# A change to a kernel

A Trainium2 kernel in raw Bass. Each change is traced through the code before it is run; then its result is given, and at the end why.

## The inputs

From the reference program:

~~~python
kernel_name = 'mk_metaformer_d1_conv_nchw256_r4_01f3b1'
~~~

The reference program's inputs, by name, type and shape:

~~~text
x: float32 [8, 64, 32, 32]
L0_conv_Wqkv: float32 [192, 64]
L0_conv_bqkv: float32 [192]
L0_conv_Wout: float32 [64, 64]
L0_conv_bout: float32 [64]
L0_ffn_Wr: float32 [64, 8]
L0_ffn_br: float32 [8]
L0_ffn_W1: float32 [8, 64, 128]
L0_ffn_b1: float32 [8, 128]
L0_ffn_W2: float32 [8, 128, 64]
L0_ffn_b2: float32 [8, 64]
L0_ffn_gamma: float32 [64]
L0_ffn_beta: float32 [64]
~~~

## The kernel

This version passes the check below. Parts that the changes do not touch are left out, as marked.

~~~python
from contextlib import ExitStack
import concourse.bass as bass
from concourse import mybir
from concourse.alu_op_type import AluOpType as ALU
F32 = mybir.dt.float32
F16 = mybir.dt.float16
BF16 = mybir.dt.bfloat16
U32 = mybir.dt.uint32
ACT = mybir.ActivationFunctionType
AX_X = mybir.AxisListType.X
P = 128
B, C, N = 8, 64, 1024
NP = B // 2
CH = N // P
G2 = 2 * CH
HALF = N // 2
HEADS = 8
D = C // HEADS
E, F = 8, 128
TOP = 2
RSQRT = 13.314428630185905
RS_A0, RS_A1, RS_A2, RS_A3 = -3.0727744284785232, 1.6324990948619877, 2.8033168883754556, 4.4108093219280375
CAPACITY = float(-(-(B * N * 5 // 4) // E))
# ... lines 24 to 38 left out
def build_program(nc, x_tok, x_cha, small, w12, consts, constb, out):
    with ExitStack() as ctx:
        def sb(name, shape, dt=F32):
            return ctx.enter_context(nc.sbuf_tensor(name, shape, dt))
        def sem(name):
            return ctx.enter_context(nc.semaphore(name))
# ... lines 45 to 48 left out
        XT = sb("XT", [P, NP, N])
        X = sb("X", [P, NP, N])
        T = sb("T", [P, NP, N])
        UT = sb("UT", [P, NP, CH, P + 2])
        U = sb("U", [P, NP, N])
        SQ = sb("SQ", [P, 2, N])
# ... lines 55 to 59 left out
        ZS, V, OUT = U, XT, XT
        w1f = SQ[:, 0, :]
# ... lines 62 to 71 left out
        p1s = sb("p1s", [P, 2, 2, C])
# ... lines 73 to 81 left out
        cbs = sb("cbs", [P, B])
# ... lines 83 to 86 left out
        r2 = sb("r2", [P, NP, G2])
# ... lines 88 to 90 left out
        R3 = sb("R3", [P, 2, 3, G2], BF16)
        RR = sb("RR", [3 * G2, 2, P], BF16)
        sw = sb("sw", [P, NP * P])
        wrbd = sb("wrbd", [P, 32])
# ... lines 95 to 101 stand in the diff
        rsm = sb("rsm", [P, 8, B])
        m8 = sb("m8", [P, B, 8])
        i8 = sb("i8", [P, B, 8], U32)
        wk = sb("wk", [P, B, TOP])
        w1g = sb("w1g", [P, 2, TOP, 2, 2, F], F16)
        w2g = sb("w2g", [P, 2, 2, TOP, C])
        iota = sb("iota", [P, E])
        i8f = sb("i8f", [P, TOP, B])
        hot = sb("hot", [P, TOP, B * E])
        hb = sb("hb", [P, 3, B * E])
        b1s = sb("b1s", [P, TOP, B])
        wz = sb("wz", [P, HALF], BF16)
# ... lines 114 to 117 left out
        def w(name, p0=0, p1=P):
            a, b = OFF_W[name]
            return wsm[p0:p1, a:b]
        def cf(name, p0=0, p1=P):
            a, b = OFF_C[name]
            return cst[p0:p1, a:b]
        def cb(name, p0=0, p1=P):
            a, b = OFF_B[name]
            return cstb[p0:p1, a:b]
        def moments(i):
            src = small_bank[0][:, 0:HALF].rearrange("p (g r) -> p g r", r=32)
# ... lines 129 to 137 left out
        pA = ctx.enter_context(nc.psum_tensor("pA", [P, N], F32))
        pB = ctx.enter_context(nc.psum_tensor("pB", [P, N], F32))
        pC = ctx.enter_context(nc.psum_tensor("pC", [P, N], F32))
        pS = ctx.enter_context(nc.psum_tensor("pS", [P, HALF], F32))
        pM = ctx.enter_context(nc.psum_tensor("pM", [P, HALF], F32))
        ut, tt = pA, pA
        cv = [[pC[:, 0:HALF], pC[:, HALF:N]], [pS[:, :], pB[:, HALF:N]]] * 2
        rb = [[pB[:, HALF:N], pA[:, HALF:N]], [pS[:, :], pM[:, :]], [pC[:, 0:HALF], pC[:, HALF:N]], [pS[:, :], pM[:, :]]]
# ... lines 146 to 154 left out
        ps_aw = pB[:, 0:HALF]
        ps_b1, ps_mt, ps_cb = ps_p1, ps_vb, [q[:, 388:392] for q in small_bank]
        ps_w1 = [pM[:, :], pB[:, HALF:N]]
        ps_w2 = [pC[:, 0:HALF // 2], pC[:, HALF:HALF + HALF // 2]]
        ps_st, ps_sc = pM, [pS, pB]
# ... lines 160 to 166 stand in the diff
        s_xh = [[sem(f"s_xh{p}{h}") for h in range(2)] for p in range(2)]
        s_x = [sem(f"s_x{p}") for p in range(NP)]
        s_ut = [sem(f"s_ut{p}") for p in range(NP)]
# ... lines 170 to 178 stand in the diff
        def split3(engine, link, b, n, src, done):
            to = slice(b, b + n)
            link(engine.tensor_copy(R3[:, to, 0, :], src))
            engine.tensor_tensor(rd[:, to, :], src, R3[:, to, 0, :], ALU.subtract)
            link(engine.tensor_tensor(R3[:, to, 1, :], src, R3[:, to, 0, :], ALU.subtract))
            engine.tensor_tensor(R3[:, to, 2, :], rd[:, to, :], R3[:, to, 1, :], ALU.subtract).then_inc(done, 1)
        def add_residual(engine, queue, p, h):
            queue.wait_ge(s["vv"], 2 * p + h + 1)
            queue.wait_ge(s["tbeta"], p + 1)
            cols = slice(h * HALF, (h + 1) * HALF)
            engine.tensor_tensor(OUT[:, p, cols], V[:, p, cols], T[:, p, cols], ALU.add).then_inc(s_fin[2 * p + h], 1)
        @block.sync
        def _(sp):
# ... lines 192 to 200 left out
            for b in range(2):
                cols = slice(b * HALF, (b + 1) * HALF)
                for half, src, done in ((0, HI, s["hi"]), (1, LO, s["lo"])):
                    sp.wait_ge(done, b + 1)
                    for h in range(2):
                        sp.dma_start(ST[half * C:(half + 1) * C, b, h * HALF:(h + 1) * HALF],
                                     src[h * C:(h + 1) * C, 0, cols]).then_inc(s_st[b], 16)
            for p in range(1, NP):
                for half, src, done in ((0, HI, s["hi"]), (1, LO, s["lo"])):
                    sp.wait_ge(done, 2 * p + 2)
                    for h in range(2):
                        sp.dma_start(ST[half * C:(half + 1) * C, 2 * p:2 * p + 2, h * HALF:(h + 1) * HALF],
                                     src[h * C:(h + 1) * C, p, :].rearrange("c (b n) -> c b n", b=2)
                                     ).then_inc(s_st[p + 1], 16)
# ... lines 215 to 221 stand in the diff
                sp.wait_ge(s_out[p], 64)
        @block.scalar
        def _(act):
            for p in range(2):
                act.dma_start(XT[:, p, HALF:N], x_tok[:, p, HALF:N]).then_inc(s_xh[p][1], 16)
            act.dma_start(cst[:, :], consts).then_inc(s_cst, 16)
            for part, done in ((0, s_w1), (1, s_w2)):
                for h in range(2):
                    act.dma_start(w12_sb[h * C:(h + 1) * C, part * HALF:(part + 1) * HALF],
                                  w12[part * C:(part + 1) * C, h * HALF:(h + 1) * HALF]).then_inc(done, 16)
            act.dma_start(cstb[:, :], constb).then_inc(s_cstb, 16)
            for p in range(NP):
                for b in range(2):
                    act.dma_start(X[C:P, p, b * HALF:(b + 1) * HALF],
                                  x_cha[b * C:(b + 1) * C, p, HALF:N]).then_inc(s_x[p], 16)
            def evac_gram(g):
                act.wait_ge(s["gram"], g + 1)
                nc.scalar.copy(Gs[:, g, :], ps_g[g]).then_inc(s["gs"], 1)
            def evac_u(p):
                act.wait_ge(s["tb"], p + 1)
                nc.scalar.copy(U[:, p, :], ut[:, :]).then_inc(s["u"], 1)
            def softmax_exp(g):
                act.wait_ge(s["sms"], g + 1)
# ... lines 245 to 247 left out
                last.then_inc(s["exs"], 1)
            def evac_b1(g):
                act.wait_ge(s["b1"], g + 1)
                nc.scalar.copy(B1s[:, g, :, :], ps_b1[g]).then_inc(s["b1s"], 1)
            def evac_mt(g):
                act.wait_ge(s["mt"], g + 1)
                nc.scalar.copy(MTs[:, 2 * g:2 * g + 2, :], ps_mt[g]).then_inc(s["mts"], 1)
            def split_w1(h):
                act.wait_ge(s["w1p"], h + 1)
                src = ps_w1[h].rearrange("p (e f) -> p e f", f=F)
                e = slice(h * E // 2, (h + 1) * E // 2)
                nc.scalar.mul(w1hl[:, e, 0, :], src, S_W).then_inc(s["w1h"], 1)
                nc.scalar.mul(w1f[:, h * HALF:(h + 1) * HALF], ps_w1[h], S_W).then_inc(s["w1f"], 1)
            def evac_scores(p):
                act.wait_ge(s["st"], p + 1)
                if p >= 2:
                    act.wait_ge(s["sc"], p - 1)
# ... lines 265 to 269 left out
            def square_t(p, b):
                act.wait_ge(s["t"], 2 * p + b + 1)
                cols = slice(b * HALF, (b + 1) * HALF)
                nc.scalar.activation(UF[:, p, cols], T[:, p, cols], ACT.Square).then_inc(s["sq2"], 1)
            def round_hi(p, b):
                act.wait_ge(s_uf[2 * p + b], 1)
                cols = slice(b * HALF, (b + 1) * HALF)
                nc.scalar.copy(HI[:, p, cols], UF[:, p, cols]).then_inc(s["hi"], 1)
            def add_beta(p):
                nc.scalar.activation(T[:, p, :], T[:, p, :], ACT.Identity, bias=w("beta")).then_inc(s["tbeta"], 1)
            act.wait_ge(s["wcp"], 1)
# ... lines 281 to 284 left out
            act.wait_ge(s["sqz"], 1)
            for h in range(2):
                nc.scalar.copy(wrbd[h * C:(h + 1) * C, h * E:(h + 1) * E],
                               ps_aw[h * C:(h + 1) * C, 3 * C:3 * C + E]).then_inc(s["wrd"], 1)
            nc.scalar.copy(wvc[:, :], ps_aw[:, 300:300 + C]).then_inc(s["wcv"], 1)
            act.wait_ge(s["bvz"], 1)
            act.wait_ge(s_wsm, 16)
            for b in range(2):
                nc.scalar.copy(bvbd[b * C:(b + 1) * C, b:b + 1], w("bv", b * C, (b + 1) * C)).then_inc(s["bvd"], 1)
# ... lines 294 to 309 left out
            for b in range(2):
                square_t(1, b)
            evac_scores(0)
            evac_scores(1)
# ... lines 314 to 330 stand in the diff
            def first_expert(k, b):
                act.wait_ge(s["top"], 1)
                return nc.scalar.value_load(i8[0:1, b, k:k + 1], min_val=0, max_val=E - 1)
            def square_last(b):
                act.wait_ge(s["mm2"], TOP * NP - 1 + b)
                cols = slice(b * HALF, (b + 1) * HALF)
                nc.scalar.activation(SQ[:, 1, cols], y_ps[:, cols], ACT.Square,
                                     bias=c2[:, B - 2 + b:B - 1 + b]).then_inc(s["sq3"], 1)
# ... lines 339 to 342 left out
            def evac_z_last():
                act.wait_ge(s["gc"], 1)
                nc.scalar.activation(ZS[:, NP - 1, HALF:N], y_ps[:, HALF:N], ACT.Identity, bias=gc2[:, :],
                                     scale=w("gamma")).then_inc(s["zs"], 1)
            def gelu_bias(p, k, b):
                if p == 0:
                    return w("b1T")[:, bass.ds(first_expert(k, b), 1)]
                act.wait_ge(s["b1d"], TOP)
                return b1s[:, k, 2 * p + b:2 * p + b + 1]
            def gelu(step, i):
                bias = gelu_bias(*unit(step, i))
                act.wait_ge(s["mm1"], 2 * step + i + 1)
                if step >= 2:
                    act.wait_ge(s["mm2"], step - 1)
                nc.scalar.activation(H[:, step % 2, i, :], h_ps[i][:, :], ACT.Gelu, bias=bias,
                                     scale=1.0 / (S_U * S_W)).then_inc(s["gelu"], 1)
            def square_z(p):
                act.wait_ge(s["mm2"], TOP * (p + 1))
                act.wait_ge(s["c2d"], 1)
                if p >= 2:
                    act.wait_ge(s["row3"], p - 1)
                for n, b in enumerate((1, 0)):
                    if n:
                        act.wait_ge(s["zs"], 2 * p + 1)
                    cols = slice(b * HALF, (b + 1) * HALF)
                    nc.scalar.activation(SQ[:, p % 2, cols], y_ps[:, cols], ACT.Square,
                                         bias=c2[:, 2 * p + b:2 * p + b + 1]).then_inc(s["sq3"], 1)
            def evac_rows3(p):
                act.wait_ge(s["row3"], p + 1)
# ... lines 372 to 402 stand in the diff
            def link(ins):
                count[0] += 1
                ins.then_inc(s["pool"], 1)
                pool.wait_ge(s["pool"], count[0])
            nc.gpsimd.memset(wz[:, :], 1.0).then_inc(s["wz"], 1)
            nc.gpsimd.memset(UT[:, :, :, 0:P + 2:P + 1], 1.0).then_inc(s["ones"], 1)
            nc.gpsimd.memset(bvbd[:, :], 0.0).then_inc(s["bvz"], 1)
            def low(p, b):
                pool.wait_ge(s["hi"], 2 * p + b + 1)
                cols = slice(b * HALF, (b + 1) * HALF)
                nc.gpsimd.tensor_tensor(LO[:, p, cols], UF[:, p, cols], HI[:, p, cols],
                                        ALU.subtract).then_inc(s["lo"], 1)
            def low_w1(h):
                pool.wait_ge(s["w1f"], h + 1)
                e = slice(h * E // 2, (h + 1) * E // 2)
                nc.gpsimd.tensor_tensor(w1hl[:, e, 1, :],
                                        w1f[:, h * HALF:(h + 1) * HALF].rearrange("p (e f) -> p e f", f=F),
                                        w1hl[:, e, 0, :], ALU.subtract).then_inc(s["w1l"], 1)
            def load_expert(p, k, b):
                return nc.gpsimd.value_load(i8[0:1, 2 * p + b, k:k + 1], min_val=0, max_val=E - 1)
            def gather_w1(p, k, b, expert):
                if p >= 2:
                    pool.wait_ge(s["mm1"], 2 * TOP * (p - 1))
                nc.gpsimd.tensor_copy(w1g[:, p % 2, k, b, :, :], w1hl[:, bass.ds(expert, 1), :, :]).then_inc(s["w1g"], 1)
            def load_experts(p):
                pool.wait_ge(s["top"], min(p + 1, 3))
# ... lines 429 to 433 left out
            def gather_w2(p, experts):
                if p >= 2:
                    pool.wait_ge(s["mm2"], TOP * (p - 1))
                for k in range(TOP):
                    for b in range(2):
                        nc.gpsimd.tensor_tensor(w2g[:, p % 2, b, k, :], w2c[:, bass.ds(experts[k][b] * C, C)],
                                                wk[:, 2 * p + b, k:k + 1].broadcast_to([P, C]),
                                                ALU.mult).then_inc(s["g2"], 1)
            def root_last(b):
                pool.wait_ge(s["mh"], 1)
                pool.wait_ge(s["red3"], NP + b)
                cols = slice(b * G2 // 2, (b + 1) * G2 // 2)
                nc.gpsimd.tensor_tensor(r3[:, NP - 1, cols], v3[:, NP - 1, cols],
                                        mhalf[:, 0:1].broadcast_to([P, G2 // 2]), ALU.pow).then_inc(s["pow3"], 1)
# ... lines 448 to 454 stand in the diff
            pool.wait_ge(s["sqz"], 2)
            pool.wait_ge(s["iota"], E)
            for h in range(2):
                nc.gpsimd.memset(wrbd[h * C:(h + 1) * C, 2 * E + h:2 * E + h + 1], C ** -0.5).then_inc(s["wrz"], 1)
# ... lines 459 to 467 stand in the diff
            low(0, 0)
            low(0, 1)
            pool.wait_ge(s["top"], 1)
            pool.wait_ge(s["w1h"], 2)
            pool.wait_ge(s["w1l"], 2)
            pool.wait_ge(s["w2v"], 2)
            experts = [[0, 0], [0, 0]]
            for b in range(2):
                experts[1][b] = load_expert(0, 1, b)
# ... lines 477 to 486 stand in the diff
                low(p, 0)
                low(p, 1)
            for p in range(NP):
# ... lines 490 to 504 left out
        def _(dve):
            count = [0]
            def link(ins, between=None):
                count[0] += 1
                ins.then_inc(s["dve"], 1)
                if between:
                    between()
                dve.wait_ge(s["dve"], count[0])
            def rsqrt(v, m, out, done, between=None, at=0):
# ... lines 514 to 524 left out
                nc.vector.scalar_tensor_tensor(out=out, in0=t, scalar=RS_A3, in1=y, op0=ALU.add,
                                               op1=ALU.mult).then_inc(done, 1)
# ... lines 527 to 534 left out
            def rstd1(p, n, between=None):
                cols = slice(p * G2, (p + n) * G2)
# ... lines 537 to 562 left out
            def att_scores(g):
                dve.wait_ge(s["s_ps"], g + 1)
                link(nc.vector.tensor_tensor(sm[:, g, :, :], vbs[:, g, 1, :, :], ps_s[g], ALU.add))
                nc.vector.tensor_reduce(nmx[:, g, :], sm[:, g, :, :], AX_X, ALU.max, negate=True).then_inc(s["sms"], 1)
            def att_probs(g):
                dve.wait_ge(s["exs"], g + 1)
                link(nc.vector.reciprocal(ssum[:, g, 1, :], ssum[:, g, 0, :]))
                nc.vector.tensor_tensor(A[:, g, :, :], Ex[:, g, :, :],
                                        ssum[:, g, 1, :].unsqueeze(2).broadcast_to([P, 2, C]),
                                        ALU.mult).then_inc(s["a_sb"], 1)
            def att_bias(g):
                dve.wait_ge(s["mts"], g + 1)
                nc.vector.tensor_tensor(cbs[:, 4 * g:4 * g + 4], w("bout").broadcast_to([P, 4]), ps_cb[g],
                                        ALU.add).then_inc(s["cbs"], 1)
            def residual1(p, batches=(0, 1)):
                dve.wait_ge(s["cbs"], p // 2 + 1)
                dve.wait_ge(s_x[p], 64)
                for b in batches:
                    cols, i = slice(b * HALF, (b + 1) * HALF), 2 * p + b
                    dve.wait_ge(s["conv"], i + 1)
                    nc.vector.scalar_tensor_tensor(out=T[:, p, cols], in0=cv[p][b], scalar=cbs[:, i:i + 1],
                                                   in1=X[:, p, cols], op0=ALU.add, op1=ALU.add).then_inc(s["t"], 1)
            def turned_stats(p, b):
                dve.wait_ge(s["tt"], 2 * (p - NP // 2) + b + 1)
# ... lines 587 to 589 left out
                last.then_inc(s["bt"], 1)
            def squared_stats():
                dve.wait_ge(s["sc"], 2)
                dve.wait_ge(s["msq"], 1)
                nc.vector.tensor_tensor(square_sums(bst2, 0, 2), moments(1), msq[:, :].rearrange("p (g h) -> p g h", h=2),
                                        ALU.subtract).then_inc(s["bt"], 1)
            def rstd2():
                dve.wait_ge(s["bt"], NP + 1)
                dve.wait_ge(s["pow1"], NP // 2)
                link(nc.vector.tensor_scalar(v2[:, :].rearrange("p (k h) -> p k h", h=2), square_sums(bst2, 0, NP),
                                             RSQRT / (C * S_U ** 2), RSQRT * EPS_T / S_U ** 2, ALU.mult, ALU.add))
                rsqrt(v2[:, :], NP * G2, r2[:, :, :].rearrange("p n k -> p (n k)"), s["pow2"])
# ... lines 602 to 618 stand in the diff
                dve.wait_ge(s["rb"], i + 1)
                cols = slice(b * HALF, (b + 1) * HALF)
                nc.vector.tensor_tensor(UF[:, p, cols], T[:, p, cols], rb[p][b], ALU.mult).then_inc(s_uf[i], 1)
            for p in range(2):
                for j in range(CH):
# ... lines 624 to 649 left out
            turned_stats(3, 0)
            squared_stats()
            turned_stats(3, 1)
# ... lines 653 to 678 stand in the diff
            def indices(i):
                return nc.vector.max_index(i8[:, i, :], m8[:, i, :], rout[:, 3, i * E:(i + 1) * E])
            largest(0)
            link(largest(1), lambda: (largest(2), largest(3)))
            indices(0)
            indices(1).then_inc(s["top"], 1)
            for i in range(4, B):
                last = largest(i)
            link(last)
# ... lines 688 to 694 stand in the diff
            link(nc.vector.reduce_sum(rsm[:, 0, :], be(rx[:, 1, 0:B * E]), AX_X))
            link(nc.vector.tensor_scalar(rsm[:, 1, :], rsm[:, 0, :], E / 2.0, None, ALU.subtract))
# ... lines 697 to 710 stand in the diff
            dve.wait_ge(s["top"], 3)
            dve.wait_ge(s["iota"], E)
            for k in range(TOP):
                last = nc.vector.tensor_copy(i8f[:, k, :], i8[:, :, k])
            link(last)
            for k in range(TOP):
                last = nc.vector.tensor_tensor(be(hot[:, k, :]), iota[:, :].unsqueeze(1).broadcast_to([P, B, E]),
# ... lines 718 to 723 left out
            for k in range(TOP):
                nc.vector.reduce_sum(b1s[:, k, :], be(hb[:, k, :]), AX_X).then_inc(s["b1d"], 1)
            dve.wait_ge(s["wkd"], 1)
            dve.wait_ge(s["b1d"], TOP)
            for k in range(TOP):
                last = nc.vector.tensor_tensor(be(hb[:, k, :]), be(hot[:, k, :]), over_e(wk[:, :, k]), ALU.mult)
            link(last)
            link(nc.vector.tensor_tensor(hb[:, 2, :], hb[:, 0, :], hb[:, 1, :], ALU.add))
# ... lines 732 to 739 stand in the diff
                dve.wait_ge(s["mm2"], TOP * (p + 1))
                for b in range(2):
                    if b:
                        dve.wait_ge(s["sq3"], 2 * p + 1)
                    cols, i = slice(b * HALF, (b + 1) * HALF), 2 * p + b
                    nc.vector.tensor_scalar(ZS[:, p, cols], y_ps[:, cols], c2[:, i:i + 1], w("gamma"),
                                            ALU.add, ALU.mult).then_inc(s["zs"], 1)
            def rstd3(p):
                dve.wait_ge(s["mom3"], p + 1)
                pm = moments_of(pM)
                nc.vector.tensor_scalar(by_half(v3[:, p, :]), pm[:, 0], RSQRT, RSQRT * EPS_T, ALU.mult,
                                        ALU.add).then_inc(s["red3"], 1)
                dve.wait_ge(s["red3"], p + 1)
                if p == 0:
                    dve.wait_ge(s["pow2"], 1)
                else:
                    dve.wait_ge(s["pow3"], p)
                rsqrt(v3[:, p, :], G2, r3[:, p, :], s["pow3"])
# ... lines 758 to 762 left out
            def scale_z(p, h):
                dve.wait_ge(s["rb3"], 2 * p + h + 1)
                cols = slice(h * HALF, (h + 1) * HALF)
                nc.vector.tensor_tensor(V[:, p, cols], ZS[:, p, cols], rb3[p][h], ALU.mult).then_inc(s["vv"], 1)
            def evac_z_first():
                dve.wait_ge(s["sq3"], 2 * NP - 1)
                nc.vector.tensor_scalar(ZS[:, NP - 1, 0:HALF], y_ps[:, 0:HALF], c2[:, B - 2:B - 1], w("gamma"),
                                        ALU.add, ALU.mult).then_inc(s["zs"], 1)
            def variance_last(b):
                dve.wait_ge(s["mom3"], NP + b)
                nc.vector.tensor_scalar(v3[:, NP - 1, b * G2 // 2:(b + 1) * G2 // 2].rearrange("p (q r) -> p q r", r=2),
                                        ps_last[b].rearrange("p (q r) -> p q r", r=32)[:, :, 0:2], 1.0, EPS_T,
# ... lines 775 to 784 stand in the diff
            scale_z(NP - 2, 0)
            scale_z(NP - 2, 1)
            variance_last(1)
            add_residual(nc.vector, dve, NP - 2, 0)
            add_residual(nc.vector, dve, NP - 2, 1)
            scale_z(NP - 1, 0)
# ... lines 791 to 794 left out
        def _(pe):
            mm = nc.tensor.matmul
            def half(ap, b):
                return ap[b * C:(b + 1) * C]
            def gram(p):
                g, l = p // 2, p % 2
                pe.wait_ge(s["ones"], 1)
# ... lines 802 to 807 left out
                if l:
                    last.then_inc(s["gram"], 1)
            def transpose_u(p):
# ... lines 811 to 814 left out
                    last = nc.tensor.transpose(ut[:, j * P:(j + 1) * P], UT[:, p, j, 1:P + 1], cf("ident"))
                last.then_inc(s["tb"], 1)
            def att_p1(g):
                pe.wait_ge(s["gs"], g + 1)
# ... lines 819 to 825 left out
                last.then_inc(s["p1"], 1)
# ... lines 827 to 852 left out
            def conv(p, b):
# ... lines 854 to 870 left out
                    last = nc.tensor.transpose(tt[:, j * P:(j + 1) * P], T[:, p, j * P:(j + 1) * P], cf("ident"))
                last.then_inc(s["tt"], 1)
            def scores(p):
# ... lines 874 to 884 left out
                if p >= NP // 2:
                    last.then_inc(s["st"], 1)
            def squares(p):
                pe.wait_ge(s["sq2"], 2 * p + 2)
# ... lines 889 to 892 left out
                last.then_inc(s["st"], 1)
            def turn_scores(p):
                pe.wait_ge(s["sr"], p + 1)
                pe.wait_ge(s["cbs"], p // 2 + 1)
                pe.wait_ge(s["mts"], p // 2 + 1)
# ... lines 898 to 901 left out
                    last = nc.tensor.transpose(ps_sc[p // 2][:, at:at + P], SR[:, p % 2, b * P:(b + 1) * P], cf("ident"))
                last.then_inc(s["sc"], 1)
# ... lines 904 to 910 left out
                    last = nc.tensor.transpose(bank[:, k * P:(k + 1) * P], rw[:, k * P:(k + 1) * P], cf("ident"))
                last.then_inc(done, 1)
            def turn(dst, l):
                return nc.tensor.transpose(dst, R3[:, l, :, :].rearrange("p k g -> p (k g)"), cb("identb"))
            def spread(dst, j0, n, p):
                for k in range(n):
                    j = j0 + k
                    last = mm(dst[:, k * P:(k + 1) * P], cb("sel")[0:3 * G2, j * P:(j + 1) * P],
                              RR[:, p % 2, :], start=True, stop=True)
                return last
            def spread2(p, b):
                pe.wait_ge(s["pow2"], 1)
                if p == 0:
# ... lines 924 to 930 stand in the diff
                else:
                    pe.wait_ge(s_uf[2 + b], 1)
                for k in range(CH // 2):
                    for h in range(2):
                        i = 2 * (b * CH // 2 + k) + h
# ... lines 936 to 953 stand in the diff
                    pe.wait_ge(s["vv"], min(2 * p + h, 2 * NP - 4))
                spread(rb3[p][h], h * CH // 2, CH // 2, p).then_inc(s["rb3"], 1)
            def centre_w1():
                pe.wait_ge(s_w1, 32)
                pe.wait_ge(s["wcv"], 1)
# ... lines 959 to 972 stand in the diff
                    mm(pM[:, :], wz[:, 0:P], wz[:, :], start=True, stop=True)
            warm_up(20)
            pe.wait_ge(s_cst, 16)
            pe.wait_ge(s_wsm, 16)
            mm(ps_aw[:, 0:3 * C + E], cf("cen2"), w("wT"), start=True, stop=True)
            mm(ps_aw[:, 260:260 + E], cf("cen2"), w("b2T"), start=True, stop=True)
# ... lines 979 to 981 left out
            last.then_inc(s["wcp"], 1)
# ... lines 983 to 1008 left out
            for b in range(2):
                conv(3, b)
# ... lines 1011 to 1013 left out
            turn_t(2, 1)
            turn_scores(0)
            turn_t(3, 0)
# ... lines 1017 to 1036 stand in the diff
                pe.wait_ge(s["top"], 1)
                expert = nc.tensor.value_load(i8[0:1, b, 0:1], min_val=0, max_val=E - 1)
                pe.wait_ge(s_st[b], 64)
                for a in range(2):
                    for h in range(2):
                        cols = slice(h * HALF, (h + 1) * HALF)
                        last = mm(h_ps[b][:, cols], w1hl[:, bass.ds(expert, 1), a, :], ST[:, b, cols],
                                  start=(a == 0), stop=(a == 1))
                last.then_inc(s["mm1"], 1)
            def up(step, i):
                p, k, b = unit(step, i)
                pe.wait_ge(s["w1g"], 2 * (TOP * p + k) + b - 1)
                pe.wait_ge(s["gelu"], 2 * (step - 1) + i + 1)
                for n, (a, src, done) in enumerate(((0, HI, s["hi"]), (1, HI, s["hi"]), (0, LO, s["lo"]))):
                    if k == 0 and n != 1:
                        pe.wait_ge(done, 2 * p + b + 1)
                    for h in range(2):
                        last = mm(h_ps[i][:, h * HALF:(h + 1) * HALF],
                                  w1g[h * C:(h + 1) * C, p % 2, k, b, a, :],
# ... lines 1056 to 1070 stand in the diff
            def down(step, i):
                p, k, b = unit(step, i)
                pe.wait_ge(s["gelu"], 2 * step + i + 1)
                pe.wait_ge(s["g2"], 2 * (TOP * p + k) + b + 1)
                for h in range(2):
                    last = mm(half(y_ps[:, b * HALF:(b + 1) * HALF], h), w2g[:, p % 2, b, k, :],
                              H[:, step % 2, i, h * HALF:(h + 1) * HALF],
# ... lines 1078 to 1080 left out
            def rows3(p):
# ... lines 1082 to 1084 left out
                else:
                    pe.wait_ge(s_uf[6], 1)
                    pe.wait_ge(s_uf[7], 1)
                moment_rows(pM, 0, SQ[:, p % 2, :]).then_inc(s["row3"], 1)
# ... lines 1089 to 1096 left out
            def rows_last(b):
# ... lines 1098 to 1100 left out
                for q in range(4):
                    last = mm(ps_last[b][32 * q:32 * (q + 1), :], cf("mean2"),
                              SQ[:, 1, b * HALF + q * P:b * HALF + (q + 1) * P], start=True, stop=True)
                last.then_inc(s["row3"], 1)
# ... lines 1105 to 1110 stand in the diff
                    for h in range(2):
                        i = b * G2 // 2 + 2 * k + h
                        last = mm(half(rb3[NP - 1][b][:, k * P:(k + 1) * P], h),
                                  r3[:, NP - 1, i:i + 1].broadcast_to([P, C]), cf("ident"), start=True, stop=True)
                last.then_inc(s["rb3"], 1)
# ... lines 1116 to 1124 stand in the diff
            for b in range(2):
                up(2, b)
            for b in range(2):
                spread2(3, b)
            for step in range(3, TOP * NP):
                q, odd = (step - 5) // TOP, step % TOP
# ... lines 1131 to 1145 left out
                if not odd and step >= 4:
                    turn3((step - 4) // TOP)
            down(TOP * NP - 1, 0)
            turn3(NP - 2)
            rows_last(0)
            down(TOP * NP - 1, 1)
            columns_last(0)
            spread3(NP - 2, 0)
# ... lines 1154 to 1160 stand in the diff
    import ml_dtypes
    import numpy as np
    import concourse.bacc as bacc
    from concourse.bass_utils import run_bass_kernel_spmd
# ... lines 1165 to 1196 left out
    sel = np.zeros((P, CH, P), np.float32)
# ... lines 1198 to 1214 left out
~~~

## The check

Each version is built for the chip and then run in the instruction-level simulator with its race detector on. The run must end, and the outputs must be finite and agree with the reference within bounds. A version can fail by a data race, a semaphore race, a deadlock, NaN or inf, wrong values, a read of memory that it has not written, or a refusal by the build. The simulator fills memory that was never written with NaN and refuses most reads of bytes that still belong to an earlier tile. The race detector takes semaphore waits and drains, with what follows from them, as order. Queue order serves between TensorE's matmuls and transposes, except in the row-tile case below; on another engine it does not order a compute instruction's write after an earlier compute instruction's read, whatever the distance. It also counts as data races, when nothing orders them, two engines on one PSUM bank and 32-partition quadrant, reads included; two matmuls from different row tiles of one tiling mode into one bank and quadrant; and two Pool instructions in which different Q7 cores both read or both write the same 16 partitions, the cores being counted from each operand's start partition. A wait on an engine's compute instruction covers its earlier compute instructions. Most reads of SBUF or PSUM bytes last written under another tensor's name are refused, padding included.

## Change 1, to the kernel above

~~~diff
--- before.py
+++ after.py
@@ -95,7 +95,8 @@
         sqbd = sb("sqbd", [P, 32])
         msq = sb("msq", [P, 2 * G2])
         SR = sb("SR", [P, 2, 2 * P])
-        brz = sb("brz", [P, 2 * P])
+        brz = sb("brz", [P, B * E])
+        ssw = sb("ssw", [P, B * E])
         ones_m = sb("ones_m", [P, P])
         rout = sb("rout", [P, 4, B * E])
         rx = sb("rx", [P, 2, (E + 1) * B])
@@ -160,7 +161,8 @@
         ps_rt3 = [pS[0:3 * G2, 0:P // 2].bitcast(BF16)] * (NP - 1)
         rb3 = [[pS[:, :], pS[:, :]]] * (NP - 2) + [[pS[:, :], pB[:, HALF:N]], [pA[:, 0:HALF], pA[:, HALF:N]]]
         ps_last = [pM[:, 0:P], pB[:, 0:P]]
-        ps_lg = [pM, pA[:, 0:HALF]]
+        ps_lg = pM[:, 0:B * E]
+        px = [pB[:, i * B * E:(i + 1) * B * E] for i in range(3)]
         s_cst, s_cstb, s_wsm, s_w1, s_w2 = sem("s_cst"), sem("s_cstb"), sem("s_wsm"), sem("s_w1"), sem("s_w2")
         s_uf = [sem(f"s_uf{i}") for i in range(B)]
         s_xt = [sem(f"s_xt{p}") for p in range(NP)]
@@ -170,9 +172,9 @@
         s_fin = [sem(f"s_fin{i}") for i in range(2 * NP)]
         s_st = [sem(f"s_st{p}") for p in range(NP + 1)]
         s_out = [sem(f"s_out{p}") for p in range(NP)]
-        names = ("ones wz iota onesm brzz brz wrz wrd w1f wcp wcv bvz bvd gram gs tb u p1 p1s s_ps sms exs a_sb b1 b1s mt mts "
-                 "cbs conv t mh gc sq2 sqz msq st sr w1p w1h w1l w2p w2v pow1 tt bt sc red2 pow2 rb hi lo lgm lg lr rexp1 rexp2 "
-                 "half_tanh rx1 rx2 rx3 wkd top w1g "
+        names = ("ones wz iota onesm brz wrz wrd w1f wcp wcv bvz bvd gram gs tb u p1 p1s s_ps sms exs a_sb b1 b1s mt mts "
+                 "cbs conv t mh gc sq2 sqz msq st sr w1p w1h w1l w2p w2v pow1 tt bt sc red2 pow2 rb hi lo lg rexp1 rexp2 "
+                 "ssw half_tanh rx1 rx2 rx3 wkd top w1g "
                  "g2 b1d c2d mm1 gelu mm2 zs sq3 row3 rw3 mom3 red3 pow3 s3 rt3 rr3 rb3 vv tbeta dve pool").split()
         s = {n: sem("s_" + n) for n in names}
         block = ctx.enter_context(nc.Block())
@@ -215,7 +217,7 @@
             for p in range(NP):
                 for b in range(2):
                     sp.wait_ge(s_fin[2 * p + b], 1)
-                    for h in range(2 if p < NP - 1 else 1):
+                    for h in range(2 if p < NP - 2 else 1):
                         sp.dma_start(out[b * C:(b + 1) * C, p, h * HALF:(h + 1) * HALF],
                                      OUT[h * C:(h + 1) * C, p, b * HALF:(b + 1) * HALF]).then_inc(s_out[p], 16)
             for p in range(NP):
@@ -314,17 +316,16 @@
             square_means()
             evac_scores(2)
             evac_scores(3)
-            round_hi(0, 0)
-            act.wait_ge(s["rx1"], 1)
-            nc.scalar.activation(rout[:, 2, :], rout[:, 1, :], ACT.Exp).then_inc(s["rexp1"], 1)
-            round_hi(0, 1)
             act.wait_ge(s["w2p"], 1)
             for h in range(2):
                 nc.scalar.copy(w2c[:, h * HALF // 2:(h + 1) * HALF // 2], ps_w2[h]).then_inc(s["w2v"], 1)
+            round_hi(0, 0)
+            act.wait_ge(s["rx1"], 1)
+            nc.scalar.activation(px[0], rout[:, 1, :], ACT.Exp).then_inc(s["rexp1"], 1)
+            round_hi(0, 1)
             nc.scalar.activation(gtab[:, :], w("bout"), ACT.Gelu)
             act.wait_ge(s["rx2"], 1)
             nc.scalar.activation(rx[:, 1, :], rx[:, 0, :], ACT.Tanh, scale=0.5).then_inc(s["rexp2"], 1)
-            round_hi(1, 0)
             def half_tanh():
                 act.wait_ge(s["rx3"], 1)
                 nc.scalar.activation(rsm[:, 7, :], rsm[:, 6, :], ACT.Tanh, scale=0.5).then_inc(s["half_tanh"], 1)
@@ -372,31 +373,39 @@
                 if p >= 2:
                     act.wait_ge(s["mom3"], p - 1)
                 nc.scalar.copy(RW[:, p % 2, 0:HALF // 2], pM[:, 0:HALF // 2]).then_inc(s["rw3"], 1)
-            for step in range(TOP * NP):
+            gelu(0, 0)
+            half_tanh()
+            gelu(0, 1)
+            gelu(1, 0)
+            round_hi(1, 0)
+            gelu(1, 1)
+            round_hi(1, 1)
+            for b in range(2):
+                round_hi(2, b)
+            square_z(0)
+            for i in range(2):
+                gelu(2, i)
+            for b in range(2):
+                round_hi(3, b)
+            for step in range(3, TOP * NP):
                 p, k = step // TOP, step % TOP
-                if k == 1 and p >= 1:
+                if k == 1 and p >= 2:
                     square_z(p - 1)
                 gelu(step, 0)
-                if k == 1 and p >= 1:
+                if k == 1:
                     evac_rows3(p - 1)
-                if step == 0:
-                    half_tanh()
                 gelu(step, 1)
-                if step == 0:
-                    round_hi(1, 1)
-                elif step + 1 < NP:
-                    for b in range(2):
-                        round_hi(step + 1, b)
-                if k == 1:
-                    add_beta(p)
+                if step != TOP * NP - 2:
+                    add_beta(min(step - 3, 3))
             for b in range(2):
                 square_last(b)
                 evac_rows_last(b)
             evac_z_last()
-            for b in range(2):
-                act.wait_ge(s_fin[2 * NP - 2 + b], 1)
-                act.dma_start(out[b * C:(b + 1) * C, NP - 1, HALF:N],
-                              OUT[C:P, NP - 1, b * HALF:(b + 1) * HALF]).then_inc(s_out[NP - 1], 16)
+            for p in range(NP - 2, NP):
+                for b in range(2):
+                    act.wait_ge(s_fin[2 * p + b], 1)
+                    act.dma_start(out[b * C:(b + 1) * C, p, HALF:N],
+                                  OUT[C:P, p, b * HALF:(b + 1) * HALF]).then_inc(s_out[p], 16)
         @block.gpsimd
         def _(pool):
             count = [0]
@@ -448,7 +457,6 @@
             nc.gpsimd.memset(wrbd[:, :], 0.0).then_inc(s["sqz"], 1)
             nc.gpsimd.memset(sqbd[:, :], 0.0).then_inc(s["sqz"], 1)
             nc.gpsimd.memset(mhalf[:, :], -0.5).then_inc(s["mh"], 1)
-            nc.gpsimd.memset(brz[:, :], 0.0).then_inc(s["brzz"], 1)
             nc.gpsimd.memset(ones_m[:, :], 1.0 / (S_U * N)).then_inc(s["onesm"], 1)
             for e in range(E):
                 nc.gpsimd.memset(iota[:, e:e + 1], float(e)).then_inc(s["iota"], 1)
@@ -459,9 +467,8 @@
                 nc.gpsimd.memset(sqbd[h * C:(h + 1) * C, 2 * E + 2 + h:2 * E + 3 + h], 1.0).then_inc(s["wrz"], 1)
                 pool.wait_ge(s["wrz"], 2 * h + 2)
             pool.wait_ge(s_wsm, 16)
-            pool.wait_ge(s["brzz"], 1)
-            nc.gpsimd.tensor_copy(brz[:, :].rearrange("p (b k e) -> p b k e", b=4, e=E)[:, :, 0, :],
-                                  w("br").unsqueeze(1).broadcast_to([P, 4, E])).then_inc(s["brz"], 1)
+            nc.gpsimd.tensor_copy(brz[:, :].rearrange("p (b e) -> p b e", e=E),
+                                  w("br").unsqueeze(1).broadcast_to([P, B, E])).then_inc(s["brz"], 1)
             pool.wait_ge(s["a_sb"], 1)
             low_w1(0)
             low_w1(1)
@@ -477,10 +484,10 @@
                 gather_w1(0, 1, b, experts[1][b])
             for b in range(2):
                 experts[0][b] = load_expert(0, 0, b)
-            low(1, 0)
             pool.wait_ge(s["wkd"], 1)
             gather_w2(0, experts)
             experts = load_experts(1)
+            low(1, 0)
             low(1, 1)
             gather_w2(1, experts)
             for p in range(2, NP):
@@ -602,17 +609,15 @@
             def weigh_scores(g):
                 dve.wait_ge(s["sc"], 2 * g + 2)
                 dve.wait_ge(s["pow2"], 1)
-                for p in range(2 * g, 2 * g + 2):
-                    src = ps_sc[g][:, p % 2 * 2 * P:(p % 2 + 1) * 2 * P].rearrange("p (j r) -> p j r", r=32)[:, :, 0:2 * E]
-                    last = nc.vector.tensor_tensor(sw[:, p * P:(p + 1) * P].rearrange("p (j h e) -> p j h e", h=2, e=E),
-                                                   src.rearrange("p j (h e) -> p j h e", h=2),
-                                                   r2[:, p, :].rearrange("p (j h) -> p j h", h=2).unsqueeze(3)
-                                                   .broadcast_to([P, CH, 2, E]), ALU.mult)
-                last.then_inc(s["lgm"], 1)
-            def read_logits(g):
-                dve.wait_ge(s["lg"], g + 1)
-                return nc.vector.reduce_sum(rout[:, 0, 4 * g * E:(4 * g + 4) * E].rearrange("p (b e) -> p b e", e=E),
-                                            ps_lg[g][:, 0:2 * P].rearrange("p (b k e) -> p b e k", b=4, e=E),
+                src = ps_sc[g][:, 0:4 * P].rearrange("p (j r) -> p j r", r=32)[:, :, 0:2 * E]
+                link(nc.vector.tensor_tensor(
+                    sw[:, 2 * g * P:2 * (g + 1) * P].rearrange("p (j h e) -> p j h e", h=2, e=E),
+                    src.rearrange("p j (h e) -> p j h e", h=2),
+                    r2[:, 2 * g:2 * g + 2, :].rearrange("p n (j h) -> p (n j) h", h=2).unsqueeze(3)
+                    .broadcast_to([P, 2 * CH, 2, E]), ALU.mult))
+            def sum_scores(g):
+                return nc.vector.reduce_sum(ssw[:, 4 * g * E:4 * (g + 1) * E].rearrange("p (b e) -> p b e", e=E),
+                                            sw[:, 2 * g * P:2 * (g + 1) * P].rearrange("p (b k e) -> p b e k", b=4, e=E),
                                             AX_X)
             def normal2(p, b):
                 i = 2 * p + b
@@ -653,26 +658,27 @@
             rstd2()
             weigh_scores(0)
             weigh_scores(1)
+            for g in range(2):
+                last = sum_scores(g)
+            last.then_inc(s["ssw"], 1)
             normal2(0, 0)
-            read_logits(0).then_inc(s["lr"], 1)
-            link(read_logits(1))
-            dve.wait_ge(s["lr"], 1)
             def be(ap):
                 return ap.rearrange("p (b e) -> p b e", e=E)
             def over_e(ap):
                 return ap.unsqueeze(2).broadcast_to([P, B, E])
-            link(nc.vector.tensor_reduce(rsm[:, 0, :], be(rout[:, 0, :]), AX_X, ALU.max))
-            nc.vector.tensor_tensor(be(rout[:, 1, :]), be(rout[:, 0, :]), over_e(rsm[:, 0, :]),
+            dve.wait_ge(s["lg"], 1)
+            link(nc.vector.tensor_reduce(rsm[:, 0, :], be(ps_lg), AX_X, ALU.max))
+            nc.vector.tensor_tensor(be(rout[:, 1, :]), be(ps_lg), over_e(rsm[:, 0, :]),
                                     ALU.subtract).then_inc(s["rx1"], 1)
             normal2(0, 1)
             dve.wait_ge(s["rexp1"], 1)
-            link(nc.vector.reduce_sum(rsm[:, 1, :], be(rout[:, 2, :]), AX_X))
+            link(nc.vector.reduce_sum(rsm[:, 1, :], be(px[0]), AX_X))
             link(nc.vector.reciprocal(rsm[:, 2, :], rsm[:, 1, :]))
-            link(nc.vector.tensor_tensor(be(rout[:, 0, :]), be(rout[:, 2, :]), over_e(rsm[:, 2, :]), ALU.mult))
-            link(nc.vector.reduce_sum(rsm[:, 3, :], rout[:, 0, :].rearrange("p (b e) -> p e b", e=E), AX_X))
-            link(nc.vector.reciprocal(rsm[:, 4, :], rsm[:, 3, :]))
-            link(nc.vector.tensor_scalar(rsm[:, 5, :], rsm[:, 4, :], CAPACITY / N, 1.0, ALU.mult, ALU.min))
-            link(nc.vector.tensor_tensor(be(rout[:, 3, :]), be(rout[:, 0, :]),
+            link(nc.vector.tensor_tensor(be(px[1]), be(px[0]), over_e(rsm[:, 2, :]), ALU.mult))
+            link(nc.vector.reduce_sum(rsm[:, 3, :], px[1].rearrange("p (b e) -> p e b", e=E), AX_X))
+            link(nc.vector.reciprocal(px[2][:, 0:B], rsm[:, 3, :]))
+            link(nc.vector.tensor_scalar(rsm[:, 5, :], px[2][:, 0:B], CAPACITY / N, 1.0, ALU.mult, ALU.min))
+            link(nc.vector.tensor_tensor(be(rout[:, 3, :]), be(px[1]),
                                          rsm[:, 5, :].unsqueeze(1).broadcast_to([P, B, E]), ALU.mult))
             def largest(i):
                 return nc.vector.max(m8[:, i, :], rout[:, 3, i * E:(i + 1) * E])
@@ -688,7 +694,7 @@
             nc.vector.tensor_tensor(rx[:, 0, B * E:], m8[:, :, 1], m8[:, :, 0], ALU.subtract)
             nc.vector.tensor_tensor(be(rx[:, 0, 0:B * E]), be(rout[:, 3, :]),
                                     m8[:, :, 0:1].broadcast_to([P, B, E]), ALU.subtract).then_inc(s["rx2"], 1)
-            normal2(1, 0)
+            normal2(2, 0)
             dve.wait_ge(s["rexp2"], 1)
             link(nc.vector.tensor_scalar(rx[:, 0, :], rx[:, 1, :], -1.0, 1.0, ALU.mult, ALU.add))
             link(nc.vector.reciprocal(rx[:, 1, :], rx[:, 0, :]))
@@ -697,14 +703,14 @@
             link(nc.vector.reciprocal(rsm[:, 2, :], rsm[:, 1, :]))
             nc.vector.scalar_tensor_tensor(out=rsm[:, 6, :], in0=rx[:, 1, B * E:], scalar=1.0, in1=rsm[:, 2, :],
                                            op0=ALU.subtract, op1=ALU.mult).then_inc(s["rx3"], 1)
-            normal2(2, 0)
+            normal2(2, 1)
             dve.wait_ge(s["half_tanh"], 1)
             nc.vector.tensor_scalar(wk[:, :, 0], rsm[:, 7, :], -0.5, 0.5, ALU.mult, ALU.add)
             nc.vector.tensor_scalar(wk[:, :, 1], rsm[:, 7, :], 0.5, 0.5, ALU.mult, ALU.add).then_inc(s["wkd"], 1)
-            normal2(2, 1)
             indices(2)
             indices(3).then_inc(s["top"], 1)
-            normal2(1, 1)
+            for b in range(2):
+                normal2(1, b)
             for i in range(4, B):
                 last = indices(i)
             last.then_inc(s["top"], 1)
@@ -732,8 +738,6 @@
             link(nc.vector.tensor_tensor(be(hb[:, 0, :]), be(hb[:, 2, :]),
                                          b2c[:, :].unsqueeze(1).broadcast_to([P, B, E]), ALU.mult))
             nc.vector.reduce_sum(c2[:, :], be(hb[:, 0, :]), AX_X).then_inc(s["c2d"], 1)
-            normal2(3, 0)
-            normal2(3, 1)
             dve.wait_ge(s["c2d"], 1)
             nc.vector.tensor_tensor(gc2[:, :], c2[:, B - 1:B], w("gamma"), ALU.mult).then_inc(s["gc"], 1)
             def evac_z(p):
@@ -775,10 +779,14 @@
                                         ALU.mult, ALU.add).then_inc(s["red3"], 1)
             for p in range(NP - 1):
                 evac_z(p)
+                if p == 0:
+                    normal2(3, 0)
+                    normal2(3, 1)
+                else:
+                    scale_z(p - 1, 0)
+                rstd3(p)
                 if p >= 1:
-                    scale_z(p - 1, 0)
                     scale_z(p - 1, 1)
-                rstd3(p)
                 rows3(p)
             evac_z_first()
             variance_last(0)
@@ -924,7 +932,7 @@
                     pe.wait_ge(s["t"], 2 * NP)
                     pe.wait_ge(s["bt"], NP + 1)
                 elif p == 1:
-                    pe.wait_ge(s["lgm"], 1)
+                    pe.wait_ge(s["lg"], 1)
                     pe.wait_ge(s["rx1"], 1)
                 elif p == 2:
                     pe.wait_ge(s["w2v"], 2)
@@ -936,18 +944,14 @@
                         last = mm(half(rb[p][b][:, k * P:(k + 1) * P], h), r2[:, p, i:i + 1].broadcast_to([P, C]),
                                   cf("ident"), start=True, stop=True)
                 last.then_inc(s["rb"], 1)
-            def bias_logits(g):
+            def bias_logits():
                 pe.wait_ge(s["brz"], 1)
-                if g == 0:
-                    pe.wait_ge(s["sr"], NP)
-                else:
-                    pe.wait_ge(s["bt"], NP + 1)
-                mm(ps_lg[g][:, 0:2 * P], cf("ident"), brz[:, :], start=True, stop=False)
-            def logits(g):
-                cols = slice(2 * g * P, (2 * g + 2) * P)
-                pe.wait_ge(s["lgm"], g + 1)
+                pe.wait_ge(s["sr"], NP)
+                mm(ps_lg, cf("ident"), brz[:, :], start=True, stop=False)
+            def logits():
+                pe.wait_ge(s["ssw"], 1)
                 pe.wait_ge(s["onesm"], 1)
-                mm(ps_lg[g][:, 0:2 * P], ones_m[:, :], sw[:, cols], start=False, stop=True).then_inc(s["lg"], 1)
+                mm(ps_lg, ones_m[:, :], ssw[:, :], start=False, stop=True).then_inc(s["lg"], 1)
             def spread3(p, h):
                 pe.wait_ge(s["rr3"], p + 1)
                 if 2 * p + h >= 1:
@@ -959,14 +963,15 @@
                 for h in range(2):
                     mm(ps_w1[h], half(cf("cend"), h), half(w12_sb[:, 0:HALF], h), start=True,
                        stop=True).then_inc(s["w1p"], 1)
-            def centre_w2():
+            def centre_w2(part):
                 pe.wait_ge(s_w2, 32)
                 pe.wait_ge(s["t"], 2 * NP - 2)
-                for e in range(E // 2):
+                for e in range(part * E // 4, (part + 1) * E // 4):
                     for h in range(2):
                         last = mm(ps_w2[h][:, e * C:(e + 1) * C], half(w12_sb[:, HALF + e * F:HALF + (e + 1) * F], h),
                                   half(cf("cend"), h)[:, 0:C], start=True, stop=True)
-                last.then_inc(s["w2p"], 1)
+                if part:
+                    last.then_inc(s["w2p"], 1)
             def warm_up(n):
                 pe.wait_ge(s["wz"], 1)
                 for _ in range(n):
@@ -1017,20 +1022,19 @@
             turn_scores(1)
             turn_t(3, 1)
             scores(2)
+            centre_w2(0)
             turn_scores(2)
             scores(3)
+            centre_w2(1)
             turn_scores(3)
-            bias_logits(0)
-            bias_logits(1)
+            bias_logits()
             spread2(0, 0)
-            logits(0)
-            logits(1)
+            logits()
             spread2(0, 1)
-            centre_w2()
+            for b in range(2):
+                spread2(2, b)
             for b in range(2):
                 spread2(1, b)
-            for b in range(2):
-                spread2(2, b)
             pe.wait_ge(s["w1h"], 2)
             pe.wait_ge(s["w1l"], 2)
             def first_up(b):
@@ -1056,15 +1060,14 @@
                                   src[h * C:(h + 1) * C, p, b * HALF:(b + 1) * HALF],
                                   start=(n == 0), stop=(n == 2))
                 last.then_inc(s["mm1"], 1)
-            def residual3(p):
-                if p == 0:
-                    pe.wait_ge(s_uf[4], 1)
-                    pe.wait_ge(s_uf[5], 1)
+            def residual3(p, batches=(0, 1)):
                 if p >= 1:
                     pe.wait_ge(s["zs"], 2 * p)
                     pe.wait_ge(s["sq3"], 2 * p)
-                pe.wait_ge(s_st[p + 1 if p else 1], 64)
-                for b in range(2):
+                for b in batches:
+                    if p == 0:
+                        pe.wait_ge(s_uf[4 + b], 1)
+                    pe.wait_ge(s_st[p + 1 if p else b], 64)
                     for h in range(2):
                         mm(half(y_ps[:, b * HALF:(b + 1) * HALF], h), cb("cenr"),
                            ST[:, 2 * p + b, h * HALF:(h + 1) * HALF], start=True, stop=False)
@@ -1105,6 +1108,9 @@
             def columns_last(b):
                 pe.wait_ge(s["rw3"], NP + b)
                 nc.tensor.transpose(ps_last[b], RW[:, 1, b * P:(b + 1) * P], cf("ident")).then_inc(s["mom3"], 1)
+            def keep_awake(n):
+                for _ in range(n):
+                    mm(pA[:, HALF:N], cb("identb"), cb("sel")[:, 0:HALF], start=True, stop=True)
             def spread_last(b):
                 pe.wait_ge(s["pow3"], NP + b)
                 for k in range(CH // 2):
@@ -1116,9 +1122,10 @@
             for b in range(2):
                 first_up(b)
             up(1, 0)
-            residual3(0)
+            residual3(0, (0,))
             down(0, 0)
             up(1, 1)
+            residual3(0, (1,))
             down(0, 1)
             for b in range(2):
                 down(1, b)
@@ -1154,7 +1161,9 @@
             spread3(NP - 2, 1)
             rows_last(1)
             columns_last(1)
+            keep_awake(2)
             spread_last(0)
+            keep_awake(3)
             spread_last(1)
 def kernel(x, L0_conv_Wqkv, L0_conv_bqkv, L0_conv_Wout, L0_conv_bout, L0_ffn_Wr, L0_ffn_br, L0_ffn_W1, L0_ffn_b1,
            L0_ffn_W2, L0_ffn_b2, L0_ffn_gamma, L0_ffn_beta):
~~~

### Trace

1. Inventory in diff order.
 - SBUF: `brz` shrinks from 256 to 64 columns; `ssw` [P,64] is new.
 - PSUM: `ps_lg` becomes `pM[:, 0:64]`; `px` is three 64-column slices of `pB`'s first bank.
 - Semaphores: `brzz`, `lgm`, `lr` go; `ssw` comes.
 - SP: stores of p=2 now send only h=0.
 - ACT: `w2c` copies move ahead of `round_hi(0, 0)`; Exp goes to `px[0]`; the step loop is peeled; `add_beta` moves; final stores cover p=2,3.
 - Pool: `brz` memset goes; `low(1, 0)` moves after `load_experts(1)`.
 - DVE: `weigh_scores` links, `sum_scores` is new, softmax uses `px`, `normal2` order changes, `rstd3` precedes `scale_z(p - 1, 1)`.
 - PE: one logits matmul pair, `centre_w2` split, `spread2(2)` before `spread2(1)`, `residual3` split by batch, `keep_awake` into `pA[:, HALF:N]`.

2. Logits shapes. `weigh_scores(g)` reads 512 columns as 16 groups of 32, uses 16 of each, and writes 256 columns of `sw` as 16x2x8. `r2[:, 2g:2g+2, :]` merges to 16x2, broadcast to 16x2x8. `sum_scores(g)` views 256 as b=4, k=8, e=8 and writes 32 columns, so two calls fill all 64 of `ssw`. `link` orders `sw` before its read. `ssw` rises once, after g=1, and covers g=0. The bias was formerly present only at k=0 and then summed; now it is present once per (b,e). The value is the same.

3. Is pM free for `bias_logits`? `pe.wait_ge(s["sr"], NP)` follows all score evacuations. The start=True bias and start=False sum share pM; `spread2(0, 0)` between them writes pB's second bank, so the written bits survive. DVE reads `ps_lg` after `lg`; `spread2(1, 1)` rewrites pM only after `rx1`, raised by the last `ps_lg` reader. pS for `spread2(1, 0)` is covered by `lg`, which follows `ssw` and hence `weigh_scores`. Closed.

4. Does `px` collide in pB's first bank? Its previous use is `ps_sc[1]`, read by the linked `weigh_scores(1)`. ACT writes `px[0]` after `rx1`, later than that. DVE reads it after `rexp1`. `normal2(0, 0)` and its PE writer use the other pB bank. The next PE use that could be an `h_ps` bank is `first_up`, which waits `top` >= 1; `top` follows the linked `rout[:, 3, :]`, the last px reader. The declaration of `h_ps` is left out, but this wait stands before both `h_ps` writes. The Trainium skill's PSUM page allows fp32 ACT and DVE writes, and at most one PSUM tensor input to a DVE instruction: each new instruction has at most one. Legal.

5. Does the `rb` count still name the right bank? PE increments: (0,0)=1, (0,1)=2, (2,0)=3, (2,1)=4, (1,0)=5, (1,1)=6, (3,0)=7, (3,1)=8. `normal2(2, 0)` waits 5, more than its 3. `normal2(2, 1)` waits 6. `normal2(1, b)` waits only 3 and 4, which by count would name batches of p=2; but it follows `normal2(2, 1)` in DVE's stream, whose wait for 6 has passed. No early read. `spread2(1)` waits `pow2`, `lg` and `rx1`, raised earlier, so waiting for 5 does not block.

6. `centre_w2` writes both pC banks after `t` >= 6, the reads of p=0..2; conv 3 lives in pS and pB. Parts take e=0,1 and e=2,3; `w2p` rises once at the end. The two row tiles h go to separate banks. ACT's copies wait `w2p`; part 1 waits nothing behind them. `spread2(2)` then waits `w2v` 2 before reusing pC.

7. ACT order run by hand. `gelu(0, 0)` needs mm1=1 from `first_up(0)`. `half_tanh` needs `rx3`, reached after `normal2(2, 0)`. PE then runs `up(1, 0)` (gelu 1), `residual3(0, (0,))` (`s_uf[4]`), and `down(0, 0)`, needing g2=1. That comes from Pool after `wkd`, which needs `half_tanh`, already issued. `gelu(1, 0)` needs mm1=3; `round_hi(1, 0)` needs `s_uf[2]`, from DVE after `top` 2. Pool reaches `low(1, 0)` after `load_experts(1)`, which needs that same `top` 2. `up(1, 1)` follows and frees `gelu(1, 1)`. No cycle.

8. `square_z(0)` needs mm2=2 from `down(1, *)`, whose gelus precede it, and `c2d`, which DVE reaches after `normal2(1, *)`. It raises sq3=1 for y's second half, then waits zs=1. `evac_z(0)` raises zs=1 from the first half, then waits sq3=1. They cross without meeting in a bank. `normal2(3, *)` waits rb 7,8, from PE after `up(2, *)`, which needs hi, lo 3,4 and gelu 3,4, all earlier. `round_hi(3, b)` follows. `hi` keeps its order.

9. `add_beta` runs at step 3 (p=0), 4 (1), 5 (2), 7 (3): four, in order. Could it overwrite T under a reader? By step 3 ACT has waited `s_uf` for all p through `round_hi`, covering DVE's `normal2` reads. PE's earlier T reads are behind the `st` waits of `evac_scores`. The later first `tbeta` does not block: vv=1 needs `evac_z(1)`, mm2=4, so step 3 gelus already ran.

10. `rstd3(p)` before `scale_z(p - 1, 1)`: `ps_rt3` is in pS, as is `rb3[p - 1][1]` for the first two. Could the transpose of p overwrite unread data? `rows3(p)` still follows `scale_z(p - 1, 1)`, though its body and the PE waits on `s3` are left out. `spread3(p, 0)` needs vv=2p, raised afterwards and not needed for mom3 of p: `spread3(p - 1, 1)` needs only vv=2p-1, from `scale_z(p - 1, 0)`, which precedes `rstd3(p)`. No printed deadlock.

11. `residual3(0, (b,))` waits `s_uf[4 + b]` for y's bank and `s_st[b]` for ST. pC is thus y's home, and each half has its reader done. For p=1 the default batches keep `s_st[2]`.

12. `keep_awake` follows `columns_last(1)`, which waits rw3=5; ACT raised it after the last gelu, so an `h_ps` read of pA is finished. `spread_last(0)` uses pA's first bank; `spread_last(1)` overwrites the second with start=True before `rb3` lets DVE read. The constants were used earlier by PE, so they are loaded.

13. Stores: p=2 and 3 get 2x16 from SP and 2x16 from ACT, total 64, matching `sp.wait_ge(s_out[p], 64)`. The destination halves are disjoint and complete. ACT's wait on `s_fin[4]`, `[5]` stands after all its compute.

14. Weighing. The riskiest new accesses are `px` in pB, closed by `pe.wait_ge(s["top"], 1)`, and the p=1 reads under a count of 3, closed by the earlier wait for 6. The rt3 transpose rests partly on unprinted lines, yet `rows3(p)` keeps its place. No printed line leads to a failure; the forecast is a pass.

Verdict before the run: it passes the check (chance of passing: 83 in 100).

### Result

The version passed the check. It also gave the right result on a Trainium2 chip.

## Why change 1 passed

A near version failed with a data race:

~~~text
PsumBankConflict: PSUM bank conflict (core 0): PE WRITE(pM) and the earlier DVE READ(pM) both use PSUM bank 7, partitions 0-31, and nothing orders them: the earlier instruction is DVE instruction #207 and engine PE is only synchronized with DVE instructions through #205.
Prior Instruction I-1226 : DVE TensorScalarPtr wait:S[s_mom3]>=4 out=[dt.float32@v3_set+48:[[64, 128], [1, 8]]] in=[dt.float32@pM_set:[[512, 128], [32, 4], [1, 2]], 1, 0.00001] op0=AluOpType.mult reverse0=False op1=AluOpType.add reverse1=False apply_transpose=False is_tensor_scalar_addr=False is_scalar_tensor_tensor=False is_tensor_tensor_scan=False negate_second_output=False  update:S[s_red3]++1
[cut]
~~~

From that version to this one:

~~~diff
--- before.py
+++ after.py
@@ -1111,5 +1111,5 @@
             def keep_awake(n):
                 for _ in range(n):
-                    mm(pM[:, :], cb("identb"), cb("sel")[:, 0:HALF], start=True, stop=True)
+                    mm(pA[:, HALF:N], cb("identb"), cb("sel")[:, 0:HALF], start=True, stop=True)
             def spread_last(b):
                 pe.wait_ge(s["pow3"], NP + b)
~~~

The easiest place to break is `keep_awake`: it adds matmuls whose results nobody uses, to a PSUM bank that must have no unordered reader. The line that keeps it right is `mm(pA[:, HALF:N], cb("identb"), cb("sel")[:, 0:HALF], start=True, stop=True)`.

The near version differs only in writing `pM[:, :]`. Its message names a PE write of pM against a DVE TensorScalarPtr that waits `s_mom3` >= 4 and writes `v3` at +48. That is `variance_last(0)` reading `ps_last[0]`, which is `pM[:, 0:P]`. `keep_awake(2)` stands after `columns_last(1)` and before `spread_last(0)`, whose `pe.wait_ge(s["pow3"], NP + b)` comes too late for it. The `rw3` wait is on ACT and does not cover that DVE read.

The rule, in the PSUM page and the message alike, is that two engines on one bank and quadrant need an order. In pA's second half the late readers are likely the gelus (`h_ps` is not printed). `columns_last(1)` waits `rw3` for 5, which ACT reaches after its last gelu. DVE reads that half again only through `rb3[NP - 1][1]`, after `spread_last(1)` has rewritten it.

The trace in hindsight. The forecast was right. Step 12 decided the case: it placed `keep_awake` behind the `rw3` wait for 5 and ahead of the rewrite by `spread_last(1)`, the same place where the near version raced. Step 14 ranked `px` and the p=1 `rb` counts as riskier; both are closed by the lines it cites.



Steps 4, 11 and 12 rested on the unprinted places of `h_ps` and `y_ps`. Step 10 rested on the left-out body of `rows3` and the left-out PE waits, and step 12's `rw3` count on the left-out body of `evac_rows_last`. The pass settles step 10's doubt about the transpose into pS, and the absence of a cycle in steps 7 to 9, for the simulator; the chip run gave right values too.

To carry over. When dummy matmuls are added to keep TensorE busy, check every engine that may still read the bank they write, and whether a wait ahead of the dummies, not one after them, covers that engine's last read.
